# A change to a kernel

A Trainium2 kernel in raw Bass. Each change is traced through the code before it is run; then its result is given, and at the end why.

## The inputs

From the reference program:

~~~python
kernel_name = 'mk_decoder_preln_d1_seqx_r4_095a4c'
~~~

The reference program's inputs, by name, type and shape:

~~~text
x: float32 [4, 1024, 256]
ctx_1024: float32 [4, 77, 256]
L0_attn_qkv_w: float32 [768, 256]
L0_attn_qkv_b: float32 [768]
L0_attn_out_w: float32 [256, 256]
L0_attn_out_b: float32 [256]
L0_xattn_Wq: float32 [256, 256]
L0_xattn_bq: float32 [256]
L0_xattn_Wk: float32 [256, 256]
L0_xattn_bk: float32 [256]
L0_xattn_Wv: float32 [256, 256]
L0_xattn_bv: float32 [256]
L0_xattn_Wo: float32 [256, 256]
L0_xattn_bo: float32 [256]
L0_ffn_W_router: float32 [256, 8]
L0_ffn_b_router: float32 [8]
L0_ffn_W1: float32 [8, 256, 1024]
L0_ffn_b1: float32 [8, 1024]
L0_ffn_W2: float32 [8, 1024, 256]
L0_ffn_b2: float32 [8, 256]
~~~

## The kernel

This version passes the check below. Parts that the changes do not touch are left out, as marked.

~~~python
from collections import Counter
from contextlib import ExitStack
import numpy as np
import concourse.bass as bass
from concourse import mybir
F32 = mybir.dt.float32
F32R = mybir.dt.float32r
F16 = mybir.dt.float16
BF16 = mybir.dt.bfloat16
I32 = mybir.dt.int32
ALU = mybir.AluOpType
ACT = mybir.ActivationFunctionType
AX = mybir.AxisListType
P = 128
NB, S, D = 4, 1024, 256
NH, DH = 16, 16
CTX = 77
NE, FF = 8, 1024
TOPK = 2
EPS = 1e-5
NT = S // P
DC = D // P
FC = FF // P
BANK = 512
NCH = S // BANK
HG = 4
NG = NH // HG
LAST = NB * NG - 1
TOK = NB * S
NTT = TOK // P
NBLK = (TOK * TOPK) // P + NE - 1
REGION = TOK + P
NIDLE = NE - 1
NROW = NE * REGION + NIDLE * P
VW = DH + 1
CT = 32
TOKEN, CODE, SECOND, MORE = range(D, D + 4)
SENT = D + 4
NSUB = S // (2 * P)
NPART = 3
PAIRS = [(0, 0), (0, 1), (0, 2), (1, 0), (1, 1), (2, 0)]
SPECIAL = len(PAIRS) * DH
MAX_ROW = SPECIAL + 4 * NSUB
ROWS = MAX_ROW + NPART
NSET = 3
NSCORE, NMAX, NBACK = 3, 2, 2
AV_BANK = NSCORE + NMAX + NBACK
NPROB = 8
UNITS = HG * NCH * NT
LEAD = 14
PACE_DONE = (4.0, 3.6, 3.6, 4.4)
PACE_NEXT = (2.8, 2.8, 2.8, 0.0)
MOST = 12
NX, NY = 4, 2
WHOLE, FORE, AFT = (0, NT), (0, NT // 2), (NT // 2, NT)
EMPTIED = {"max": "maxed", "max_turn": "nrow", "turn": "turned", "proj": "rest", "vproj": "values",
# ... lines 57 to 59 left out
PARTS = {"proj": (DC, 10), "vproj": (2, 11), "out": (2, 11), "cross": (2, 18), "cross_out": (2, 16), "logits": (2, 12)}
class Plan:
    def __init__(self):
        self.steps = []
        self.rings = {"max": [], "back": []}
        self.place = {}
        self.free = {}
        self.number = {}
        self.counts = Counter()
        self.open = False
    def add(self, *step):
        self.counts[step[0]] += 1
        self.number[step] = self.counts[step[0]]
        self.steps.append(step)
        self.fills(step)
    def fills(self, step):
        if step[0] in EMPTIED and step not in self.place:
            ring = self.ring(step)
            self.place[step] = len(ring)
            ring.append(step)
    def ring(self, step):
        return self.rings["max" if step[0] == "max" else "back"]
    def parts(self, step):
        return PARTS.get(step[0], (1, 0))[0]
    def add_part(self, i, *step):
        self.open = i < self.parts(step) - 1
        if not self.open:
            self.add(*step)
        else:
            self.fills(step)
            self.steps.append(("part", i, *step))
    def upto(self, *step):
        return self.number[step]
    def bank(self, *step):
        if step[0] == "max":
            return NSCORE + self.place[step] % NMAX
        return NSCORE + NMAX + self.place[step] % NBACK
    def emptier(self, *step):
        ring = self.ring(step)
        at = self.place[step] - (NMAX if step[0] == "max" else NBACK)
        return (EMPTIED[ring[at][0]], *ring[at][1:]) if at >= 0 else None
def pause(steps):
    for _ in range(steps):
        yield 0
def plan():
    p = Plan()
    add = p.add
    users = {"done": [None, None], "next": [None, None]}
    def in_parts(*step):
        for i in range(p.parts(step)):
            p.add_part(i, *step)
            if i < p.parts(step) - 1:
                yield PARTS[step[0]][1]
    def layer_norm(which, b, tiles):
        for tt in range(*tiles):
# ... lines 115 to 121 left out
        for tt in range(*tiles):
# ... lines 123 to 125 left out
    def turn(which, b, tiles):
        mine = users["next" if which == "pre" else "done"]
        for c in range(DC):
            for four in range(tiles[0] // 4, tiles[1] // 4):
                if c == 0 and mine[four]:
                    p.free["turned", which, b, c, four] = mine[four]
                add("turn", which, b, c, four)
                add("turned", which, b, c, four)
                yield 6
        yield 0
    def prepare(b):
        yield from layer_norm("pre", b, WHOLE)
        if b + 1 < NB:
            add("fetch_next", b + 1)
        yield from pause(3 if b else 0)
        yield from turn("pre", b, WHOLE)
        while b and now["unit"] < spread_unit.get(NG * b - 1, NB * S) + 16:
            yield 0
        if b == 0:
            add("scale_q")
        for mo in range(DC):
            for a in range(2):
                for ch in range(NCH):
                    yield from in_parts("proj", b, mo, a, ch)
                    for kind in ("high", "rest", "mid", "low"):
                        add(kind, b, mo, a, ch)
                    if a == 1 and ch == NCH - 1:
                        split.add((b, mo))
                        spread_when_ready()
                    yield 10
        for two in range(NT // 2):
            yield from in_parts("vproj", b, two)
            add("values", b, two)
            yield 11
        users["next"][:] = [("vproj", b, NT // 2 - 1)] * NCH
    def context_products():
        add("context_in")
        yield from pause(10)
        for c in range(DC):
            add("c_turn", c)
            add("c_turned", c)
            yield 6
        for which in range(2):
            for mo in range(DC):
                add("kv", which, mo)
                add("kv_made", which, mo)
                yield 14
        for mo in range(DC):
            add("qk", mo)
            add("qk_made", mo)
            yield 14
        add("cb")
        add("cb_made")
        yield 14
        for b in range(NB):
            add("cv", b)
            add("cv_made", b)
            yield 10
        add("fetch", 0)
        users["done"][:] = [("cv", NB - 1)] * NCH
# ... lines 186 to 188 left out
        whole = tiles == WHOLE
        mine = users["done"]
        for tt in range(*tiles):
            add("bias1", b, tt)
        yield from pause(4)
        yield from turn("on", b, tiles)
        for two in twos:
# ... lines 196 to 199 left out
        yield from layer_norm("mid", b, tiles)
        for tt in range(*tiles):
            add("bias2", b, tt)
        yield from pause(4 if whole else 0)
        yield from turn("mid", b, tiles)
# ... lines 205 to 213 left out
        for two in twos:
# ... lines 215 to 233 left out
    def route(b, tiles):
        whole = tiles == WHOLE
# ... lines 236 to 249 left out
        add("rows", b, tiles)
# ... lines 251 to 253 left out
        for tt in range(*tiles):
            for which in range(TOPK):
                add("scatter", b, tt, which)
                yield from pause(2 if whole else 0)
            if tt % 4 == 3:
                yield 0
    def done_batches():
        yield from context_products()
        for b in range(1, NB):
            while now["ended"] < NG * b:
                yield 0
            yield from complete(b - 1, WHOLE)
        while ("on", LAST, 0) not in p.number:
            yield 0
        yield from complete(NB - 1, FORE)
    def next_batches():
        for b in range(1, NB):
            while now["ended"] < NG * (b - 1):
                yield 0
            yield from prepare(b)
    def spread_when_ready():
        while now["spread"] < NB * NG:
            G = now["spread"]
            if (G >= NSET and now["ended"] <= G - NSET) or (G // NG, G % NG * HG // 8) not in split:
                return
            add("spread", G)
            spread_unit[G] = now["unit"]
            now["spread"] += 1
    def row_maxima(G):
        for hh in range(HG):
            for qt in range(NT):
                for kc in range(NCH):
                    add("max", G, hh, qt, kc)
                    add("maxed", G, hh, qt, kc)
                    now["maxima"] += 1
                    yield
        add("nmax", G)
        placing.append(row_place(G))
    def row_place(G):
        yield from pause(3)
        add("max_turn", G)
        yield
        add("nrow", G)
        add("max_rows", G)
    def all_maxima():
        for G in range(1, NB * NG):
            while now["spread"] <= G:
                yield
            yield from row_maxima(G)
    def finish(G, ch):
        add("av", G, ch)
        yield from pause(2)
        add("av_turn", G, ch)
        yield
        add("on", G, ch)
    def step_on(parts):
        if parts and not p.open and next(parts[0], "end") == "end":
            parts.pop(0)
    now = {"unit": 0, "ended": 0, "spread": 0, "maxima": 0}
    placing, closing = [], []
    split, spread_unit = set(), {}
    done = done_batches()
    coming = next_batches()
    opening = prepare(0)
    for _ in range(NT // 2 + 3):
        next(opening)
    add("fill")
    add("specials")
    next(done)
    for _ in opening:
        pass
    add("late_in")
    for i, _ in enumerate(row_maxima(0)):
        if i % 2:
            next(done, None)
    while placing:
        step_on(placing)
    maxima = all_maxima()
# ... lines 332 to 348 left out
    for G in range(NB * NG):
        def unit(ch, kt, hh):
            add("score", G, ch, kt, hh)
            add("exp", G, ch, kt, hh)
            now["unit"] += 1
            late = now["unit"] + UNITS + LEAD - now["maxima"]
            for _ in range(min(late, 2)):
                next(maxima, None)
            step_on(placing)
        waiting = []
        for ch in range(NCH):
            for kt in range(NT):
                for hh in range(HG):
                    unit(ch, kt, hh)
                    if hh == 2 and waiting:
                        c_, k_ = waiting.pop(0)
                        add("attend", G, c_, k_)
# ... lines 366 to 388 left out
PREFETCH = {LAST - 3: [("w1", n) for n in range(5)], LAST - 2: [("w1", n) for n in range(5, 7)],
            LAST - 1: [("w1", 7)] + [("w2", n) for n in range(4)],
            LAST: [("w2", n) for n in range(4, 8)] + [("b1", None), ("b2", None)]}
NWEIGHTS = sum(len(parts) for parts in PREFETCH.values())
def build(nc, t):
    p = plan()
    with ExitStack() as ctx:
        names = ["x0_in0", "x0_in1", "x0_in2", "x0_in3", "x_in", "x_next", "proj_in", "special_in", "special_out", "late_in",
                 "context_in", "max_rows", "stored", "scattered", "idle_zeroed", "weights_in", "added",
                 "first_set", "filled", "chain", "specials_rounded", "q_specials", "k_ones", "slopes_done", "zeroed", "route_in",
                 "zero_at", "blocks_known", "xi_turned", "xiT_made", "act_w1", "dve_w1",
                 "up_fore", "up_aft", "hid_fore", "hid_aft", "down", "yo_made"]
        names += [f"spread{i}_{pair}" for i in range(NSET) for pair in range(HG // 2)]
        names += [f"slots_in{i}" for i in range(NX)]
        names = sorted({*names, *p.counts})
        sem = {n: ctx.enter_context(nc.semaphore(n)) for n in names}
        ps = ctx.enter_context(nc.psum_tensor("ps", [P, 8, BANK], F32))
        dram = lambda name, shape: nc.dram_tensor(name, shape, F32, kind="Internal").ap()
        rows_in = dram("expert_rows", [NROW, SENT])
        kspec_dram = nc.dram_tensor("key_special_rows", [NH * DH, S], BF16, kind="Internal").ap()
        qspec_dram = nc.dram_tensor("query_special_rows", [DH, S], BF16, kind="Internal").ap()
        sb = lambda name, shape, dt=F32: ctx.enter_context(nc.sbuf_tensor(name, shape, dt))
        ident = sb("ident", [P, P])
        steps = sb("steps", [P, P])
        no_rows = sb("no_rows", [P, SENT])
# ... lines 414 to 417 left out
        with ExitStack() as stack:
            sb = lambda name, shape, dt=F32: stack.enter_context(nc.sbuf_tensor(name, shape, dt))
# ... lines 420 to 436 left out
            on = sb("on", [P, NT, D])
# ... lines 438 to 444 left out
            slopes = sb("slopes", [P, NH, P], F16)
            ramps = sb("ramps", [P, 2, P], F16)
# ... lines 447 to 458 left out
            earlier, every = sb("earlier", [P, P]), sb("every", [P, P])
# ... lines 460 to 463 left out
            upto = sb("upto", [P, NT + 1, NE])
# ... lines 465 to 468 left out
        with ExitStack() as stack:
            sb = lambda name, shape, dt=F32: stack.enter_context(nc.sbuf_tensor(name, shape, dt))
# ... lines 471 to 485 left out
        kraw = prob[:, 0:4, :].rearrange("p a n -> p (a n)").rearrange("p (a n) -> p a n", a=2)
        kround = qa[2][:, 0:2, :]
        qraw = on[0:DH, 0:4, :].rearrange("p a n -> p (a n)")
        qround = ka[2][0:DH, 0, :]
        ramp_in = on[:, 4, :].rearrange("p (a n) -> p a n", a=2)
        slope_in = sc[:, 0, 0:NH]
# ... lines 492 to 495 left out
        NC = NB * CTX
# ... lines 497 to 504 left out
        used = 2 * NBLK * NE + NE * NTT
        ended, row = (idle[:, used + i * NBLK:used + (i + 1) * NBLK] for i in range(2))
        pT_of = lambda b, four: av[0:CTX, :] if (b, four) == (NB - 1, NCH - 1) else pT[:, :]
        n_rows = 2 * len(PAIRS) + 1
        spread_in = lambda G: 16 * n_rows * HG // 2 * (G // NSET + 1)
        attend_of = lambda G, ch, kt: (G * NCH + ch) * NT + kt + 1
        unit_of = lambda G, ch, kt, hh: ((G * NCH + ch) * NT + kt) * HG + hh
        n_scatters = lambda b: 16 * TOPK * NT * (b + 1)
# ... lines 513 to 516 left out
        def _(e):
# ... lines 518 to 523 left out
            for kind, *k in p.steps:
# ... lines 525 to 529 left out
                    e.wait_ge(sem["specials_rounded"], 2)
# ... lines 531 to 533 left out
                    e.wait_ge(sem["k_ones"], 1)
                    for i in range(NSET):
                        for hh in range(HG):
                            e.dma_start(qa[i][SPECIAL:MAX_ROW, hh, :], qspec_dram).then_inc(sem["q_specials"], 16)
# ... lines 538 to 546 left out
                    e.wait_ge(sem["zeroed"], 1)
# ... lines 548 to 550 left out
                elif kind == "spread":
                    G, = k
                    b, g, i = G // NG, G % NG, G % NSET
                    mo = g * HG // 8
                    e.wait_ge(sem["high"], p.upto("high", b, mo, 1, NCH - 1))
                    e.wait_ge(sem["mid"], p.upto("mid", b, mo, 1, NCH - 1))
                    e.wait_ge(sem["low"], p.upto("low", b, mo, 1, NCH - 1))
                    if G >= NSET:
                        e.wait_ge(sem["attend"], attend_of(G - NSET, NCH - 1, NT - 1))
                    if G == 0:
                        e.wait_ge(sem["k_ones"], 1)
                        e.wait_ge(sem["special_out"], 32)
                        e.wait_ge(sem["slopes_done"], 1)
                    for hh in range(HG):
                        h = g * HG + hh
                        r = (h % 8) * DH
                        done = sem[f"spread{i}_{hh // 2}"]
                        for j, (of_q, of_k) in enumerate(PAIRS):
                            rows = slice(DH * j, DH * (j + 1))
                            e.dma_start(qa[i][rows, hh, :], split[of_q][0][r:r + DH, mo, :]).then_inc(done, 16)
                            e.dma_start(ka[i][rows, hh, :], split[of_k][1][r:r + DH, mo, :]).then_inc(done, 16)
                        e.dma_start(ka[i][SPECIAL:MAX_ROW, hh, :], kspec_dram[h * DH:(h + 1) * DH, :]).then_inc(done, 16)
                elif kind == "max_rows":
                    G, = k
                    e.wait_ge(sem["nrow"], G + 1)
                    for hh in range(HG):
                        for n in range(NPART):
                            e.dma_start(qa[G % NSET][MAX_ROW + n:MAX_ROW + n + 1, hh, :],
                                        nparts[hh * NT:(hh + 1) * NT, n, :]).then_inc(sem["max_rows"], 16)
                elif kind == "store":
                    b, tiles = k
                    e.wait_ge(sem["add2"], p.upto("add2", b, last_of(tiles) // 2))
                    e.dma_start(out_rows(b)[:, part_of(tiles), :], xr[:, part_of(tiles), :]).then_inc(sem["stored"], 16)
                elif kind == "prefetch" and k[0] in PREFETCH:
                    G, = k
                    for made in range(LAST - NG + 1, LAST + 1):
                        for pair in range(HG // 2):
                            e.wait_ge(sem[f"spread{made % NSET}_{pair}"], spread_in(made))
                    e.wait_ge(sem["attend"], attend_of(G, NCH - 1, NT - 1))
                    for name, n in PREFETCH[G]:
                        if name == "w1":
# ... lines 592 to 613 left out
        def _(e):
            def side_bank(*step, first=True):
                before = p.emptier(*step)
                if before and first:
                    e.wait_ge(sem[before[0]], p.upto(*before))
                return p.bank(*step)
            for kind, *k in p.steps:
# ... lines 621 to 627 left out
                if kind == "score":
                    G, ch, kt, hh = k
                    b, g, i, u = G // NG, G % NG, G % NSET, unit_of(*k)
                    if (ch, kt, hh) == (0, 0, 0):
                        e.wait_ge(sem["max_rows"], 16 * HG * NPART * (G + 1))
                        if g == 0:
                            e.wait_ge(sem["values"], p.upto("values", b, NT // 2 - 1))
                    if u >= NSCORE:
                        e.wait_ge(sem["exp"], u - NSCORE + 1)
                    bank = u % NSCORE
                    m = e.matmul(ps[:, bank, :], ka[i][0:ROWS, hh, kt * P:(kt + 1) * P],
# ... lines 639 to 648 left out
                    e.wait_ge(sem["exp"], unit_of(G, ch, kt, HG - 1) + 1)
# ... lines 650 to 661 left out
                elif kind == "max":
                    G, hh, qt, kc = k
                    g, i = G % NG, G % NSET
                    if (qt, kc) == (0, 0) and hh % 2 == 0:
                        e.wait_ge(sem[f"spread{i}_{hh // 2}"], spread_in(G))
                    if G == 0 and (hh, qt, kc) == (0, 0, 0):
                        e.wait_ge(sem["slopes_done"], 1)
                        e.wait_ge(sem["q_specials"], 16 * NSET * HG)
                    bank = side_bank(kind, *k)
                    m = e.matmul(ps[:, bank, :], qa[i][0:MAX_ROW, hh, qt * P:(qt + 1) * P],
# ... lines 672 to 676 left out
                elif kind == "max_turn":
                    G, = k
# ... lines 679 to 684 left out
                        e.wait_ge(sem["proj_in"], 64)
                    if c == 0 and which == "on":
                        e.wait_ge(sem["on"], p.upto("on", NG * b + NG - 1, four))
# ... lines 688 to 698 left out
                            e.wait_ge(sem["scale_q"], 1)
# ... lines 700 to 717 left out
                            e.wait_ge(sem["late_in"], 7 * 16)
# ... lines 719 to 811 left out
            def turn_block(n):
                e.wait_ge(sem[f"slots_in{n % NX}"], 16 * (n // NX + 1))
                if n:
                    e.wait_ge(sem["xiT_made"], n)
                for c in range(DC):
                    m = e.transpose(ps[:, 0, c * P:(c + 1) * P], xi[n % NX][:, c * P:(c + 1) * P], ident[:, :])
                m.then_inc(sem["xi_turned"], 1)
# ... lines 819 to 832 left out
            def down(n):
                bank = 5 + n % 2
                if n >= 2:
                    e.wait_ge(sem["yo_made"], n - 1)
                for c in range(FC):
                    if c == 0:
                        e.wait_ge(sem["hid_fore"], n + 1)
                    elif c == FC // 2:
                        e.wait_ge(sem["hid_aft"], n + 1)
                    m = e.matmul(ps[:, bank, 0:D], hidT[n % 2][:, c, :], w2[:, bass.ds(expert[n], 1), c, :].rearrange("p a f -> p (a f)"),
                                 start=(c == 0), stop=(c == FC - 1))
                m.then_inc(sem["down"], 1)
# ... lines 845 to 858 left out
        def _(e):
            for kind, *k in p.steps:
# ... lines 861 to 865 left out
                    e.activation(prob[:, u % NPROB, :], ps[:, u % NSCORE, :], ACT.Exp).then_inc(sem["exp"], 1)
# ... lines 867 to 890 left out
                    e.activation(turned_of(which)[:, c, four * BANK:(four + 1) * BANK], ps[:, p.bank("turn", *k), :], ACT.Copy).then_inc(sem["turned"], 1)
                elif kind == "high":
                    b, mo, a, ch = k
                    if (mo, a, ch) == (0, 0, 0):
                        if b == 0:
                            e.wait_ge(sem["scale_q"], 1)
                        for G in range(NG * (b - 1), NG * b) if b else ():
                            for pair in range(HG // 2):
                                e.wait_ge(sem[f"spread{G % NSET}_{pair}"], spread_in(G))
                    e.wait_ge(sem["proj"], p.upto("proj", *k))
                    e.activation(split[0][a][:, mo, ch * BANK:(ch + 1) * BANK], ps[:, p.bank("proj", *k), :], ACT.Identity,
                                 bias=bqk[:, a, mo:mo + 1]).then_inc(sem["high"], 1)
                elif kind == "cross_exp":
                    b, tiles = k
# ... lines 905 to 919 left out
            def copy_block(n):
                e.wait_ge(sem["xi_turned"], n + 1)
                if n >= 2:
                    e.wait_ge(sem["up_aft"], n - 1)
                e.activation(xiT[n % 2][:, :, :].rearrange("p c n -> p (c n)"), ps[:, 0, 0:D], ACT.Copy).then_inc(sem["xiT_made"], 1)
            def pick_weights(n):
                expert[n] = e.value_load(expert_of[0:1, n:n + 1], min_val=0, max_val=NE - 1)
                if n >= 2:
                    e.wait_ge(sem["up_aft"], n - 1)
                e.activation(w1_now[n % 2][:, 0, :], w1[:, bass.ds(expert[n], 1), 0, :].rearrange("p a f -> p (a f)"), ACT.Copy).then_inc(sem["act_w1"], 1)
            def hidden(n):
                e.wait_ge(sem["up_fore"], n + 1)
                if n >= 2:
                    e.wait_ge(sem["down"], n - 1)
                for q in range(FC // 2):
                    m = e.activation(hidT[n % 2][:, q, :], ps[:, 1 + 2 * (n % 2), q * P:(q + 1) * P], ACT.Relu,
                                     bias=b1[:, bass.ds(expert[n], 1), q])
                m.then_inc(sem["hid_fore"], 1)
# ... lines 938 to 954 left out
        def split_rest(e, kind, b, mo, a, ch):
            n, cols = p.upto("rest", b, mo, a, ch), slice(ch * BANK, (ch + 1) * BANK)
            if kind == "mid":
                if (mo, a, ch) == (0, 0, 0) and b:
                    for G in range(NG * (b - 1), NG * b):
                        for pair in range(HG // 2):
                            e.wait_ge(sem[f"spread{G % NSET}_{pair}"], spread_in(G))
                e.wait_ge(sem["rest"], n)
                e.tensor_copy(split[1][a][:, mo, cols], rest_of[n % 2][:, :]).then_inc(sem["mid"], 1)
            else:
                e.wait_ge(sem["mid"], n)
                e.tensor_tensor(split[2][a][:, mo, cols], rest_of[n % 2][:, :], split[1][a][:, mo, cols], ALU.subtract).then_inc(sem["low"], 1)
        @block.vector
        def _(e):
            links = [0]
            def then(ins):
                links[0] += 1
                ins.then_inc(sem["chain"], 1)
                e.wait_ge(sem["chain"], links[0])
            e.memset(minus_half[:, :], -0.5)
            e.memset(ones_row[:, :], 1.0).then_inc(sem["first_set"], 1)
            for kind, *k in p.steps:
                if kind == "maxed":
                    G, hh, qt, kc = k
                    e.wait_ge(sem["max"], p.upto("max", *k))
                    e.tensor_reduce(rmax[:, G % 2, hh * NT + qt, kc:kc + 1], ps[:, p.bank("max", *k), :], AX.X, ALU.max).then_inc(sem["maxed"], 1)
                elif kind == "nmax":
                    G, = k
                    e.wait_ge(sem["maxed"], HG * NT * NCH * (G + 1))
                    e.tensor_reduce(nmax[:, :], rmax[:, G % 2, :, :], AX.X, ALU.max).then_inc(sem["nmax"], 1)
                elif kind == "nrow":
                    G, = k
                    e.wait_ge(sem["max_turn"], G + 1)
                    if G:
                        e.wait_ge(sem["max_rows"], 16 * HG * NPART * G)
                    then(e.tensor_scalar(nrow[:, :], ps[0:HG * NT, p.bank("max_turn", G), 0:P], -1.0, None, ALU.mult))
                    then(e.tensor_copy(nparts[:, 0, :], nrow[:, :]))
                    then(e.tensor_tensor(nrest[:, :], nrow[:, :], nparts[:, 0, :], ALU.subtract))
                    then(e.tensor_copy(nparts[:, 1, :], nrest[:, :]))
                    e.tensor_tensor(nparts[:, 2, :], nrest[:, :], nparts[:, 1, :], ALU.subtract).then_inc(sem["nrow"], 1)
                elif kind == "on":
                    G, ch = k
# ... lines 997 to 1001 left out
                        e.wait_ge(sem["on"], p.upto("on", G, ch) - 1)
# ... lines 1003 to 1007 left out
                        rden[:, :].rearrange("p (t h) -> p t h", h=HG).unsqueeze(3).broadcast_to([P, 4, HG, DH]), ALU.mult).then_inc(sem["on"], 1)
# ... lines 1009 to 1028 left out
                elif kind == "shift":
# ... lines 1030 to 1032 left out
                    i = lane(which)
                    e.scalar_tensor_tensor(out=shift2[i][:, part], in0=mv2[i][:, part, 0], scalar=-1.0, in1=rstd2[i][:, part],
                                           op0=ALU.mult, op1=ALU.mult).then_inc(sem["shift"], 1)
                elif kind == "fill":
                    e.memset(vt[0][:, :, :], 1.0)
                    e.memset(vt[1][:, :, :], 1.0).then_inc(sem["filled"], 1)
                    for i in range(NSET):
                        m = e.memset(ka[i][SPECIAL:P, :, :], 1.0)
                    m.then_inc(sem["k_ones"], 1)
                elif kind == "specials":
                    e.wait_ge(sem["special_in"], 64)
                    e.wait_ge(sem["proj_in"], 64)
                    e.tensor_copy(kround, kraw).then_inc(sem["specials_rounded"], 1)
                    e.tensor_copy(qround, qraw).then_inc(sem["specials_rounded"], 1)
                    e.tensor_copy(ramps[:, :, :], ramp_in)
                    for h in range(NH):
                        m = e.tensor_scalar(slopes[:, h, :], ident[:, :], slope_in[:, h:h + 1], None, ALU.mult)
                    m.then_inc(sem["slopes_done"], 1)
                elif kind == "scale_q":
                    e.wait_ge(sem["proj_in"], 64)
                    e.tensor_scalar(wqkv[:, :, 0:D], wqkv[:, :, 0:D], DH ** -0.5, None, ALU.mult)
                    then(e.tensor_scalar(bqk[:, 0, :], bqk[:, 0, :], DH ** -0.5, None, ALU.mult))
                    e.engine_nop().then_inc(sem["scale_q"], 1)
                elif kind == "rest":
                    b, mo, a, ch = k
                    n = p.upto("rest", *k)
                    e.wait_ge(sem["high"], p.upto("high", *k))
                    if n > 2:
                        e.wait_ge(sem["low"], n - 2)
                    e.scalar_tensor_tensor(out=rest_of[n % 2][:, :], in0=ps[:, p.bank("proj", *k), :], scalar=bqk[:, a, mo:mo + 1],
                                           in1=split[0][a][:, mo, ch * BANK:(ch + 1) * BANK], op0=ALU.add, op1=ALU.subtract).then_inc(sem["rest"], 1)
                elif kind in ("mid", "low") and k[0] == 0:
                    split_rest(e, kind, *k)
                elif kind == "values":
                    b, two = k
                    e.wait_ge(sem["vproj"], p.upto("vproj", *k))
                    if two == 0:
                        if b < 2:
                            e.wait_ge(sem["filled"], 1)
                        else:
                            e.wait_ge(sem["attend"], attend_of(NG * (b - 1) - 1, NCH - 1, NT - 1))
# ... lines 1074 to 1126 left out
                    e.wait_ge(sem["late_in"], 7 * 16)
# ... lines 1128 to 1131 left out
                    e.tensor_scalar(no_rows[:, TOKEN:TOKEN + 1].bitcast(I32), steps[:, P - 1:P], float(TOK), None, ALU.add).then_inc(sem["zeroed"], 1)
# ... lines 1133 to 1141 left out
                    def pick(which, src):
                        then(e.tensor_reduce(top[which][:, part], src[:, part, :], AX.X, ALU.max))
                        then(e.tensor_tensor(tmp[:, part, :], src[:, part, :], bc(top[which][:, part]), ALU.is_equal))
                        then(e.tensor_tensor(tmp[:, part, :], tmp[:, part, :], be(pick_order[:, :]), ALU.mult))
                        then(e.tensor_reduce(first[:, part], tmp[:, part, :], AX.X, ALU.max))
                        then(e.tensor_tensor(chosen[which][:, part, :], bc(first[:, part]), be(pick_order[:, :]), ALU.is_equal))
# ... lines 1148 to 1186 left out
                        e.tensor_tensor(xn[:, part, MORE], top[0][:, part], top[1][:, part], ALU.subtract).then_inc(sem["rows"], 1)
# ... lines 1188 to 1208 left out
            def pick_weights(n):
                expert[n] = e.value_load(expert_of[0:1, n:n + 1], min_val=0, max_val=NE - 1)
                if n >= 2:
                    e.wait_ge(sem["up_aft"], n - 1)
                e.tensor_copy(w1_now[n % 2][:, 1, :], w1[:, bass.ds(expert[n], 1), 1, :].rearrange("p a f -> p (a f)")).then_inc(sem["dve_w1"], 1)
            def hidden(n):
                e.wait_ge(sem["up_aft"], n + 1)
                if n >= 2:
                    e.wait_ge(sem["down"], n - 1)
                for q in range(FC // 2):
                    f = FC // 2 + q
                    m = e.tensor_scalar(hidT[n % 2][:, f, :], ps[:, 2 + 2 * (n % 2), q * P:(q + 1) * P],
                                        b1[:, bass.ds(expert[n], 1), f], 0.0, ALU.add, ALU.max)
                m.then_inc(sem["hid_aft"], 1)
            def weigh_block(n):
                y, w, bw, x = yo[n % NY], weight[n % NY], bias[n % NY], xi[n % NX]
                e.wait_ge(sem[f"slots_in{n % NX}"], 16 * (n // NX + 1))
                if n >= NY:
                    e.wait_ge(sem["added"], 16 * (n - NY + 1))
                then(e.scalar_tensor_tensor(out=w[:, :], in0=x[:, CODE:CODE + 1], scalar=code_of[:, n:n + 1], in1=x[:, MORE:MORE + 1],
                                            op0=ALU.is_equal, op1=ALU.mult))
                then(e.tensor_tensor(w[:, :], w[:, :], x[:, SECOND:SECOND + 1], ALU.add))
                then(e.tensor_scalar(bw[:, :], b2_all[:, bass.ds(expert[n], 1), :].rearrange("p a f -> p (a f)"), w[:, :], None, ALU.mult))
                e.wait_ge(sem["down"], n + 1)
                e.scalar_tensor_tensor(out=y[:, :], in0=ps[:, 5 + n % 2, 0:D], scalar=w[:, :], in1=bw[:, :],
                                       op0=ALU.mult, op1=ALU.add).then_inc(sem["yo_made"], 1)
# ... lines 1235 to 1249 left out
        def _(e):
            for kind, *k in p.steps:
                if kind == "rstd":
                    which, b, tiles = k
                    part = part_of(tiles)
                    if which == "pre" and b == 0:
                        e.wait_ge(sem["first_set"], 1)
                    e.wait_ge(sem["aggr"], p.upto("aggr", *k))
                    i = lane(which)
                    e.tensor_tensor(rstd2[i][:, part], varp2[i][:, part], minus_half[:, part], ALU.pow).then_inc(sem["rstd"], 1)
                elif kind in ("mid", "low") and k[0]:
                    split_rest(e, kind, *k)
                elif kind == "fetch_next":
                    b, = k
                    e.wait_ge(sem["norm"], p.upto("norm", "pre", b - 1, NT - 1))
                    e.dma_start(xr_next[:, :, :], x_rows(b)).then_inc(sem["x_next"], 16)
# ... lines 1266 to 1283 left out
                        e.wait_ge(sem["late_in"], 7 * 16)
                    e.tensor_tensor(xr[:, tt, :], xr[:, tt, :], bo_all[:, :], ALU.add).then_inc(sem["bias1"], 1)
                elif kind == "bias2":
                    b, tt = k
                    if tt % 4 == 0:
                        e.wait_ge(sem["norm"], p.upto("norm", "mid", b, NT - 1 if b < NB - 1 else tt + 3))
                    e.tensor_tensor(xr[:, tt, :], xr[:, tt, :], xbo_all[:, :], ALU.add).then_inc(sem["bias2"], 1)
                elif kind == "scatter":
                    b, tt, which = k
                    tiles = WHOLE if b < NB - 1 else (FORE, AFT)[tt // 4]
                    if (tt, which) == (tiles[0], 0):
                        e.wait_ge(sem["rows"], p.upto("rows", b, tiles))
                    e.indirect_dma_start(rows_in, bass.IndirectOffsetOnAxis(ap=slot[which][:, b * NT + tt:b * NT + tt + 1], axis=0),
                                         xn[:, tt, :], None).then_inc(sem["scattered"], 16)
            e.wait_ge(sem["weights_in"], 16 * NWEIGHTS)
            e.wait_ge(sem["scattered"], n_scatters(NB - 1))
# ... lines 1300 to 1309 left out
def constants():
    slopes = 0.5 ** np.arange(NH)
# ... lines 1312 to 1324 left out
    ramps = np.stack([-2.0 * np.maximum(0, p - f), -2.0 * np.maximum(0, f - p)]) / 16.0
    first = np.tile(np.arange(P, dtype=np.float32)[None, :] * P, (P, 1))
# ... lines 1327 to 1336 left out
def kernel(**inputs):
# ... lines 1338 to 1357 left out
    t = {k: nc.dram_tensor("in_" + k, v.shape, mybir.dt.from_np(v.dtype), kind="ExternalInput").ap()
         for k, v in arrays.items()}
    t["out"] = nc.dram_tensor("out", [TOK + P, D], F32, kind="ExternalOutput").ap()
# ... lines 1361 to 1364 left out
~~~

## The check

Each version is built for the chip and then run in the instruction-level simulator with its race detector on. The run must end, and the outputs must be finite and agree with the reference within bounds. A version can fail by a data race, a semaphore race, a deadlock, NaN or inf, wrong values, a read of memory that it has not written, or a refusal by the build. The simulator fills memory that was never written with NaN and refuses most reads of bytes that still belong to an earlier tile.

## Change 1, to the kernel above

~~~diff
--- before.py
+++ after.py
@@ -42,6 +42,7 @@
 SPECIAL = len(PAIRS) * DH
 MAX_ROW = SPECIAL + 4 * NSUB
 ROWS = MAX_ROW + NPART
+TWO_ONES = float(np.array(0x3F803F80, np.uint32).view(np.float32))
 NSET = 3
 NSCORE, NMAX, NBACK = 3, 2, 2
 AV_BANK = NSCORE + NMAX + NBACK
@@ -49,7 +50,7 @@
 UNITS = HG * NCH * NT
 LEAD = 14
 PACE_DONE = (4.0, 3.6, 3.6, 4.4)
-PACE_NEXT = (2.8, 2.8, 2.8, 0.0)
+PACE_NEXT = (2.4, 2.4, 2.4, 0.0)
 MOST = 12
 NX, NY = 4, 2
 WHOLE, FORE, AFT = (0, NT), (0, NT // 2), (NT // 2, NT)
@@ -66,6 +67,7 @@
         self.free = {}
         self.number = {}
         self.counts = Counter()
+        self.after = {}
         self.open = False
     def add(self, *step):
         self.counts[step[0]] += 1
@@ -139,8 +141,6 @@
             add("fetch_next", b + 1)
         yield from pause(3 if b else 0)
         yield from turn("pre", b, WHOLE)
-        while b and now["unit"] < spread_unit.get(NG * b - 1, NB * S) + 16:
-            yield 0
         if b == 0:
             add("scale_q")
         for mo in range(DC):
@@ -149,15 +149,24 @@
                     yield from in_parts("proj", b, mo, a, ch)
                     for kind in ("high", "rest", "mid", "low"):
                         add(kind, b, mo, a, ch)
-                    if a == 1 and ch == NCH - 1:
-                        split.add((b, mo))
-                        spread_when_ready()
                     yield 10
+            if b:
+                staging.append(stage_out(b, mo))
+            else:
+                for _ in stage_out(b, mo):
+                    pass
+                yield 0
         for two in range(NT // 2):
             yield from in_parts("vproj", b, two)
             add("values", b, two)
             yield 11
         users["next"][:] = [("vproj", b, NT // 2 - 1)] * NCH
+    def stage_out(b, mo):
+        yield from pause(5)
+        add("stage", b, mo)
+        yield from pause(4)
+        split.add((b, mo))
+        spread_when_ready()
     def context_products():
         add("context_in")
         yield from pause(10)
@@ -254,6 +263,8 @@
         for tt in range(*tiles):
             for which in range(TOPK):
                 add("scatter", b, tt, which)
+                if whole:
+                    p.after["scatter", b, tt, which] = p.counts["exp"]
                 yield from pause(2 if whole else 0)
             if tt % 4 == 3:
                 yield 0
@@ -277,7 +288,6 @@
             if (G >= NSET and now["ended"] <= G - NSET) or (G // NG, G % NG * HG // 8) not in split:
                 return
             add("spread", G)
-            spread_unit[G] = now["unit"]
             now["spread"] += 1
     def row_maxima(G):
         for hh in range(HG):
@@ -310,8 +320,8 @@
         if parts and not p.open and next(parts[0], "end") == "end":
             parts.pop(0)
     now = {"unit": 0, "ended": 0, "spread": 0, "maxima": 0}
-    placing, closing = [], []
-    split, spread_unit = set(), {}
+    placing, closing, staging = [], [], []
+    split = set()
     done = done_batches()
     coming = next_batches()
     opening = prepare(0)
@@ -320,12 +330,13 @@
     add("fill")
     add("specials")
     next(done)
+    while not split:
+        next(opening)
+    add("late_in")
+    for i, _ in enumerate(row_maxima(0)):
+        next(done if i % 2 else opening, None)
     for _ in opening:
         pass
-    add("late_in")
-    for i, _ in enumerate(row_maxima(0)):
-        if i % 2:
-            next(done, None)
     while placing:
         step_on(placing)
     maxima = all_maxima()
@@ -355,6 +366,7 @@
             for _ in range(min(late, 2)):
                 next(maxima, None)
             step_on(placing)
+            step_on(staging)
         waiting = []
         for ch in range(NCH):
             for kt in range(NT):
@@ -395,10 +407,10 @@
     with ExitStack() as ctx:
         names = ["x0_in0", "x0_in1", "x0_in2", "x0_in3", "x_in", "x_next", "proj_in", "special_in", "special_out", "late_in",
                  "context_in", "max_rows", "stored", "scattered", "idle_zeroed", "weights_in", "added",
-                 "first_set", "filled", "chain", "specials_rounded", "q_specials", "k_ones", "slopes_done", "zeroed", "route_in",
+                 "first_set", "filled", "chain", "specials_rounded", "q_specials", "k_ones", "staged0", "staged1", "slopes_done", "zeroed", "route_in",
                  "zero_at", "blocks_known", "xi_turned", "xiT_made", "act_w1", "dve_w1",
                  "up_fore", "up_aft", "hid_fore", "hid_aft", "down", "yo_made"]
-        names += [f"spread{i}_{pair}" for i in range(NSET) for pair in range(HG // 2)]
+        names += [f"spread{i}" for i in range(NSET)]
         names += [f"slots_in{i}" for i in range(NX)]
         names = sorted({*names, *p.counts})
         sem = {n: ctx.enter_context(nc.semaphore(n)) for n in names}
@@ -407,6 +419,7 @@
         rows_in = dram("expert_rows", [NROW, SENT])
         kspec_dram = nc.dram_tensor("key_special_rows", [NH * DH, S], BF16, kind="Internal").ap()
         qspec_dram = nc.dram_tensor("query_special_rows", [DH, S], BF16, kind="Internal").ap()
+        stage = nc.dram_tensor("parts_of_rows", [2, 2, NPART, D, S], BF16, kind="Internal").ap()
         sb = lambda name, shape, dt=F32: ctx.enter_context(nc.sbuf_tensor(name, shape, dt))
         ident = sb("ident", [P, P])
         steps = sb("steps", [P, P])
@@ -505,8 +518,8 @@
         used = 2 * NBLK * NE + NE * NTT
         ended, row = (idle[:, used + i * NBLK:used + (i + 1) * NBLK] for i in range(2))
         pT_of = lambda b, four: av[0:CTX, :] if (b, four) == (NB - 1, NCH - 1) else pT[:, :]
-        n_rows = 2 * len(PAIRS) + 1
-        spread_in = lambda G: 16 * n_rows * HG // 2 * (G // NSET + 1)
+        spread_in = lambda G: 16 * (2 * len(PAIRS) + 1) * (G // NSET + 1)
+        staged_in = lambda b: 16 * 2 * NPART * (b + 1)
         attend_of = lambda G, ch, kt: (G * NCH + ch) * NT + kt + 1
         unit_of = lambda G, ch, kt, hh: ((G * NCH + ch) * NT + kt) * HG + hh
         n_scatters = lambda b: 16 * TOPK * NT * (b + 1)
@@ -552,31 +565,36 @@
                     G, = k
                     b, g, i = G // NG, G % NG, G % NSET
                     mo = g * HG // 8
-                    e.wait_ge(sem["high"], p.upto("high", b, mo, 1, NCH - 1))
-                    e.wait_ge(sem["mid"], p.upto("mid", b, mo, 1, NCH - 1))
-                    e.wait_ge(sem["low"], p.upto("low", b, mo, 1, NCH - 1))
+                    e.wait_ge(sem[f"staged{mo}"], staged_in(b))
                     if G >= NSET:
                         e.wait_ge(sem["attend"], attend_of(G - NSET, NCH - 1, NT - 1))
                     if G == 0:
                         e.wait_ge(sem["k_ones"], 1)
                         e.wait_ge(sem["special_out"], 32)
                         e.wait_ge(sem["slopes_done"], 1)
-                    for hh in range(HG):
-                        h = g * HG + hh
-                        r = (h % 8) * DH
-                        done = sem[f"spread{i}_{hh // 2}"]
-                        for j, (of_q, of_k) in enumerate(PAIRS):
-                            rows = slice(DH * j, DH * (j + 1))
-                            e.dma_start(qa[i][rows, hh, :], split[of_q][0][r:r + DH, mo, :]).then_inc(done, 16)
-                            e.dma_start(ka[i][rows, hh, :], split[of_k][1][r:r + DH, mo, :]).then_inc(done, 16)
-                        e.dma_start(ka[i][SPECIAL:MAX_ROW, hh, :], kspec_dram[h * DH:(h + 1) * DH, :]).then_inc(done, 16)
+                    heads = slice(g * HG * DH, (g + 1) * HG * DH)
+                    by_row = lambda rows: rows.rearrange("(h d) n -> d h n", d=DH)
+                    for j, (of_q, of_k) in enumerate(PAIRS):
+                        rows = slice(DH * j, DH * (j + 1))
+                        e.dma_start(qa[i][rows, :, :], by_row(stage[b % 2, 0, of_q, heads, :])).then_inc(sem[f"spread{i}"], 16)
+                        e.dma_start(ka[i][rows, :, :], by_row(stage[b % 2, 1, of_k, heads, :])).then_inc(sem[f"spread{i}"], 16)
+                    e.dma_start(ka[i][SPECIAL:MAX_ROW, :, :], by_row(kspec_dram[heads, :])).then_inc(sem[f"spread{i}"], 16)
+                elif kind == "stage":
+                    b, mo = k
+                    e.wait_ge(sem["high"], p.upto("high", b, mo, 1, NCH - 1))
+                    e.wait_ge(sem["mid"], p.upto("mid", b, mo, 1, NCH - 1))
+                    e.wait_ge(sem["low"], p.upto("low", b, mo, 1, NCH - 1))
+                    if b >= 2 and mo == 0:
+                        for G in range(NG * (b - 2), NG * (b - 1)):
+                            e.wait_ge(sem[f"spread{G % NSET}"], spread_in(G))
+                    for n in range(NPART):
+                        for a in range(2):
+                            e.dma_start(stage[b % 2, a, n, mo * P:(mo + 1) * P, :], split[n][a][:, mo, :]).then_inc(sem[f"staged{mo}"], 16)
                 elif kind == "max_rows":
                     G, = k
                     e.wait_ge(sem["nrow"], G + 1)
-                    for hh in range(HG):
-                        for n in range(NPART):
-                            e.dma_start(qa[G % NSET][MAX_ROW + n:MAX_ROW + n + 1, hh, :],
-                                        nparts[hh * NT:(hh + 1) * NT, n, :]).then_inc(sem["max_rows"], 16)
+                    for n in range(NPART):
+                        e.dma_start(qa[G % NSET][MAX_ROW + n:MAX_ROW + n + 1, :, :], nparts[:, n, :]).then_inc(sem["max_rows"], 16)
                 elif kind == "store":
                     b, tiles = k
                     e.wait_ge(sem["add2"], p.upto("add2", b, last_of(tiles) // 2))
@@ -584,8 +602,7 @@
                 elif kind == "prefetch" and k[0] in PREFETCH:
                     G, = k
                     for made in range(LAST - NG + 1, LAST + 1):
-                        for pair in range(HG // 2):
-                            e.wait_ge(sem[f"spread{made % NSET}_{pair}"], spread_in(made))
+                        e.wait_ge(sem[f"spread{made % NSET}"], spread_in(made))
                     e.wait_ge(sem["attend"], attend_of(G, NCH - 1, NT - 1))
                     for name, n in PREFETCH[G]:
                         if name == "w1":
@@ -629,7 +646,7 @@
                     G, ch, kt, hh = k
                     b, g, i, u = G // NG, G % NG, G % NSET, unit_of(*k)
                     if (ch, kt, hh) == (0, 0, 0):
-                        e.wait_ge(sem["max_rows"], 16 * HG * NPART * (G + 1))
+                        e.wait_ge(sem["max_rows"], 16 * NPART * (G + 1))
                         if g == 0:
                             e.wait_ge(sem["values"], p.upto("values", b, NT // 2 - 1))
                     if u >= NSCORE:
@@ -662,8 +679,8 @@
                 elif kind == "max":
                     G, hh, qt, kc = k
                     g, i = G % NG, G % NSET
-                    if (qt, kc) == (0, 0) and hh % 2 == 0:
-                        e.wait_ge(sem[f"spread{i}_{hh // 2}"], spread_in(G))
+                    if (hh, qt, kc) == (0, 0, 0):
+                        e.wait_ge(sem[f"spread{i}"], spread_in(G))
                     if G == 0 and (hh, qt, kc) == (0, 0, 0):
                         e.wait_ge(sem["slopes_done"], 1)
                         e.wait_ge(sem["q_specials"], 16 * NSET * HG)
@@ -891,12 +908,10 @@
                     e.activation(turned_of(which)[:, c, four * BANK:(four + 1) * BANK], ps[:, p.bank("turn", *k), :], ACT.Copy).then_inc(sem["turned"], 1)
                 elif kind == "high":
                     b, mo, a, ch = k
-                    if (mo, a, ch) == (0, 0, 0):
-                        if b == 0:
-                            e.wait_ge(sem["scale_q"], 1)
-                        for G in range(NG * (b - 1), NG * b) if b else ():
-                            for pair in range(HG // 2):
-                                e.wait_ge(sem[f"spread{G % NSET}_{pair}"], spread_in(G))
+                    if (mo, a, ch) == (0, 0, 0) and b == 0:
+                        e.wait_ge(sem["scale_q"], 1)
+                    if (a, ch) == (0, 0) and b:
+                        e.wait_ge(sem[f"staged{mo}"], staged_in(b - 1))
                     e.wait_ge(sem["proj"], p.upto("proj", *k))
                     e.activation(split[0][a][:, mo, ch * BANK:(ch + 1) * BANK], ps[:, p.bank("proj", *k), :], ACT.Identity,
                                  bias=bqk[:, a, mo:mo + 1]).then_inc(sem["high"], 1)
@@ -955,10 +970,8 @@
         def split_rest(e, kind, b, mo, a, ch):
             n, cols = p.upto("rest", b, mo, a, ch), slice(ch * BANK, (ch + 1) * BANK)
             if kind == "mid":
-                if (mo, a, ch) == (0, 0, 0) and b:
-                    for G in range(NG * (b - 1), NG * b):
-                        for pair in range(HG // 2):
-                            e.wait_ge(sem[f"spread{G % NSET}_{pair}"], spread_in(G))
+                if (a, ch) == (0, 0) and b:
+                    e.wait_ge(sem[f"staged{mo}"], staged_in(b - 1))
                 e.wait_ge(sem["rest"], n)
                 e.tensor_copy(split[1][a][:, mo, cols], rest_of[n % 2][:, :]).then_inc(sem["mid"], 1)
             else:
@@ -971,6 +984,9 @@
                 links[0] += 1
                 ins.then_inc(sem["chain"], 1)
                 e.wait_ge(sem["chain"], links[0])
+            for i in range(NSET):
+                m = e.memset(ka[i][SPECIAL:P, :, :].bitcast(F32), TWO_ONES)
+            m.then_inc(sem["k_ones"], 1)
             e.memset(minus_half[:, :], -0.5)
             e.memset(ones_row[:, :], 1.0).then_inc(sem["first_set"], 1)
             for kind, *k in p.steps:
@@ -986,7 +1002,7 @@
                     G, = k
                     e.wait_ge(sem["max_turn"], G + 1)
                     if G:
-                        e.wait_ge(sem["max_rows"], 16 * HG * NPART * G)
+                        e.wait_ge(sem["max_rows"], 16 * NPART * G)
                     then(e.tensor_scalar(nrow[:, :], ps[0:HG * NT, p.bank("max_turn", G), 0:P], -1.0, None, ALU.mult))
                     then(e.tensor_copy(nparts[:, 0, :], nrow[:, :]))
                     then(e.tensor_tensor(nrest[:, :], nrow[:, :], nparts[:, 0, :], ALU.subtract))
@@ -1033,21 +1049,10 @@
                     i = lane(which)
                     e.scalar_tensor_tensor(out=shift2[i][:, part], in0=mv2[i][:, part, 0], scalar=-1.0, in1=rstd2[i][:, part],
                                            op0=ALU.mult, op1=ALU.mult).then_inc(sem["shift"], 1)
-                elif kind == "fill":
-                    e.memset(vt[0][:, :, :], 1.0)
-                    e.memset(vt[1][:, :, :], 1.0).then_inc(sem["filled"], 1)
-                    for i in range(NSET):
-                        m = e.memset(ka[i][SPECIAL:P, :, :], 1.0)
-                    m.then_inc(sem["k_ones"], 1)
                 elif kind == "specials":
                     e.wait_ge(sem["special_in"], 64)
-                    e.wait_ge(sem["proj_in"], 64)
                     e.tensor_copy(kround, kraw).then_inc(sem["specials_rounded"], 1)
                     e.tensor_copy(qround, qraw).then_inc(sem["specials_rounded"], 1)
-                    e.tensor_copy(ramps[:, :, :], ramp_in)
-                    for h in range(NH):
-                        m = e.tensor_scalar(slopes[:, h, :], ident[:, :], slope_in[:, h:h + 1], None, ALU.mult)
-                    m.then_inc(sem["slopes_done"], 1)
                 elif kind == "scale_q":
                     e.wait_ge(sem["proj_in"], 64)
                     e.tensor_scalar(wqkv[:, :, 0:D], wqkv[:, :, 0:D], DH ** -0.5, None, ALU.mult)
@@ -1061,7 +1066,7 @@
                         e.wait_ge(sem["low"], n - 2)
                     e.scalar_tensor_tensor(out=rest_of[n % 2][:, :], in0=ps[:, p.bank("proj", *k), :], scalar=bqk[:, a, mo:mo + 1],
                                            in1=split[0][a][:, mo, ch * BANK:(ch + 1) * BANK], op0=ALU.add, op1=ALU.subtract).then_inc(sem["rest"], 1)
-                elif kind in ("mid", "low") and k[0] == 0:
+                elif kind in ("mid", "low") and k[0:2] == [0, 0]:
                     split_rest(e, kind, *k)
                 elif kind == "values":
                     b, two = k
@@ -1257,8 +1262,18 @@
                     e.wait_ge(sem["aggr"], p.upto("aggr", *k))
                     i = lane(which)
                     e.tensor_tensor(rstd2[i][:, part], varp2[i][:, part], minus_half[:, part], ALU.pow).then_inc(sem["rstd"], 1)
-                elif kind in ("mid", "low") and k[0]:
+                elif kind in ("mid", "low") and k[0:2] != [0, 0]:
                     split_rest(e, kind, *k)
+                elif kind == "fill":
+                    e.memset(vt[0][:, :, :], 1.0)
+                    e.memset(vt[1][:, :, :], 1.0).then_inc(sem["filled"], 1)
+                elif kind == "specials":
+                    e.wait_ge(sem["special_in"], 64)
+                    e.wait_ge(sem["proj_in"], 64)
+                    e.tensor_copy(ramps[:, :, :], ramp_in)
+                    for h in range(NH):
+                        m = e.tensor_scalar(slopes[:, h, :], ident[:, :], slope_in[:, h:h + 1], None, ALU.mult)
+                    m.then_inc(sem["slopes_done"], 1)
                 elif kind == "fetch_next":
                     b, = k
                     e.wait_ge(sem["norm"], p.upto("norm", "pre", b - 1, NT - 1))
@@ -1293,6 +1308,8 @@
                     tiles = WHOLE if b < NB - 1 else (FORE, AFT)[tt // 4]
                     if (tt, which) == (tiles[0], 0):
                         e.wait_ge(sem["rows"], p.upto("rows", b, tiles))
+                    if (kind, *k) in p.after:
+                        e.wait_ge(sem["exp"], p.after[kind, *k])
                     e.indirect_dma_start(rows_in, bass.IndirectOffsetOnAxis(ap=slot[which][:, b * NT + tt:b * NT + tt + 1], axis=0),
                                          xn[:, tt, :], None).then_inc(sem["scattered"], 16)
             e.wait_ge(sem["weights_in"], 16 * NWEIGHTS)
~~~

### Trace

1. Diff in order.
   - `TWO_ONES`: a float constant. `PACE_NEXT` goes to 2.4. `p.after`: a new dict.
   - `prepare`: the unit wait goes, and `stage_out` adds "stage" before a spread is allowed.
   - Scatter: a new `exp` wait when `whole`.
   - Opening: interleaved with `row_maxima(0)`; `late_in` moves earlier; `step_on(staging)` runs per unit.
   - Semaphores: `staged0`, `staged1` and one `spread{i}` per set. DRAM `stage` [2,2,3,256,1024] BF16.
   - SP spread reads DRAM; "stage" writes it; `max_rows` uses three DMAs instead of twelve.
   - PE, ACT and DVE thresholds follow. `high` and `mid` wait on `staged{mo}`.
   - DVE: the `ka` memset moves to the front.
   - GPSIMD: takes `fill`, part of `specials`, and `mid`/`low` for all but (b, mo) = (0, 0).

2. Constant and memset. `ka[i][SPECIAL:P, :, :].bitcast(F32)` covers partitions 96 to 127, a quadrant start. 0x3F803F80 is two BF16 ones, and it is a finite fp32, so the written bits are exact. `ka` matches BF16 `kspec_dram` through its DMA. Score reads rows up to ROWS = 115; rows 112 to 114 are these ones. `qround` is `ka[2]` rows 0 to 15, disjoint. SP still waits `k_ones` 1, so the earlier write only helps.

3. Staging counts. `stage` issues 3 x 2 = 6 DMAs per (b, mo): 96 on `staged{mo}`. `staged_in(0)` = 96 and `staged_in(3)` = 384. Spread issues 2*6+1 = 13 DMAs: 208 on `spread{i}`; `spread_in(0)` = 208, `spread_in(15)` = 16*13*6 = 1248. Set 0 serves G = 0, 3, 6, 9, 12, 15, six times. Both agree.

4. Can a later increment satisfy a `staged` wait early? Stage (b+1, mo) waits for `high` of batch b+1, whose first tile on ACT waits `staged{mo}` at `staged_in(b)`. Increments of b+1 therefore begin only after all six of b landed. For `spread{i}`, spread G+3 waits `attend` of G, which follows `max` G, which waited the whole 208. The DMA page's warning about two in-flight DMAs sharing a semaphore is met, since each wait takes the full total of a phase.

5. Overwriting. `split[0]` is rewritten by `high` (b, mo) after `staged_in(b - 1)`; `split[1]` by `mid` with its own wait; `split[2]` by `low`, which waits `mid` >= n on the same engine, so it inherits that wait. DRAM slot b%2 is rewritten at b >= 2 after all four spreads of b-2. The mo = 1 stage has no wait of its own but stands later on the same SP queue, behind that wait. Those spreads are planned: `prepare(b)` begins at `ended` >= 4(b-1), so G up to 4(b-1)-1 has been spread.

6. Shapes. `stage[b % 2, 0, of_q, heads, :]` is 64 x 1024; "(h d) n -> d h n" gives [16, 4, 1024], as does `qa[i][rows, :, :]`. Row mo*128 + (h%8)*16 equals h*16, so head rows agree. `kspec_dram[heads, :]` likewise fills 16 rows. For `max_rows`, [1, 4, 1024] takes [32, 128]: partition hh*8+qt goes to hh*1024 + qt*128, the same order as the old four pieces. Partition is dim 0 alone on both sides. Counts: 48 per G, used in score and `nrow`.

7. Does interleaving break a PSUM group or the two-bank back ring? `next(done if i % 2 else opening, None)` ignores `p.open`. Proj part 0 takes place n, exactly one `done` step follows and takes at most n+1 (other bank), then part 1 and its `rest`. The next `done` step takes n+2, whose emptier is that `rest`, already planned. Two `done` placements inside one open group would deadlock, but strict alternation gives only one, and `placing` is not stepped in this loop. Opening has about 17 yields left against 32 even turns, so it ends here, and `spread` 2 enters the plan. In that stretch `done` runs only context products, without parts.

8. Split of `mid`/`low` between engines. Tiles 1 to 4 are on DVE, 5 to 8 on GPSIMD. Can GPSIMD's fifth increment stand in for DVE's fourth when SP waits `low` >= 4? GPSIMD `mid` 5 waits `rest` >= 5, and `rest` 5 sits behind `low` 4 on DVE, a strict FIFO. `low` 4 itself waits `mid` >= 4. `rest` 7 waits `low` >= 5, which also guards `rest_of`. Ordered. GPSIMD operands are SBUF, so its PSUM ban is not touched.

9. `fill` and `specials` on GPSIMD. `values` waits `filled` before writing `vt`. `slopes` and `ramps` are read by `max` after `slopes_done`, and spread 0 waits it too. `ramp_in` lies in `on`, whose overwriting follows `max` through PE. `slope_in` lies in `sc`; its writers are left out, though in `complete` they would follow group 3. DVE drops `proj_in`, yet `kraw` and `qraw` are special inputs; that the four `special_in` DMAs fill them rests on omitted lines. GPSIMD keeps both waits for `ident`.

10. Scatter wait. `p.after[...] = p.counts["exp"]` names only `exp` steps already planned, whose visible needs come earlier in the plan. GPSIMD therefore waits for something that cannot wait for this scatter. One engine increments `exp`. The key `(kind, *k)` matches.

11. Plan progress. `stage_out` for b >= 1 needs about ten free units out of 64 per group; the open span of a proj part is short. Proj and vproj cost about 250 and turns 24; whether a pace of 2.4 finishes `prepare` within four groups depends partly on omitted pacing lines. `late_in` moves ahead of vproj; its destinations are left out. `prefetch` waits all spreads, which follow all stages, so `split` is free then.

12. Weighing. No printed line leaves an access open. The riskiest new access is the reuse of DRAM `stage` slots by b >= 2, closed by `e.wait_ge(sem[f"spread{G % NSET}"], spread_in(G))` on SP. Next is the interleaved opening, closed by alternation. Residual doubt sits in omitted destinations of `late_in` and `special_in`, and in `sc`. The forecast is that the version passes.

Verdict before the run: it passes the check (chance of passing: 79 in 100).

### Result

The version passed the check. It also gave the right result on a Trainium2 chip.

## Why change 1 passed

A near version failed with a data race:

~~~text
RaceCondition: Serialization hazard (Pool instruction with Q7 core 6 writing SBUF partitions 96-111 then Pool instruction with Q7 core 0 writing SBUF partitions 96-111): the earlier instruction is Pool instruction #8 and engine Pool is only synchronized with Pool instructions through #4 when the current instruction issues; two Q7 cores both reading, or both writing, the same 16 SBUF partitions at the same time can corrupt data and hang the Pool engine (seen on trn2 hardware). Make the Pool engine wait for the earlier instruction's completion before it issues the current one.
Earlier instruction:
[cut]
~~~

From that version to this one:

~~~diff
--- before.py
+++ after.py
@@ -43,4 +43,5 @@
 MAX_ROW = SPECIAL + 4 * NSUB
 ROWS = MAX_ROW + NPART
+TWO_ONES = float(np.array(0x3F803F80, np.uint32).view(np.float32))
 NSET = 3
 NSCORE, NMAX, NBACK = 3, 2, 2
@@ -984,4 +985,7 @@
                 ins.then_inc(sem["chain"], 1)
                 e.wait_ge(sem["chain"], links[0])
+            for i in range(NSET):
+                m = e.memset(ka[i][SPECIAL:P, :, :].bitcast(F32), TWO_ONES)
+            m.then_inc(sem["k_ones"], 1)
             e.memset(minus_half[:, :], -0.5)
             e.memset(ones_row[:, :], 1.0).then_inc(sem["first_set"], 1)
@@ -1046,4 +1050,8 @@
                     e.scalar_tensor_tensor(out=shift2[i][:, part], in0=mv2[i][:, part, 0], scalar=-1.0, in1=rstd2[i][:, part],
                                            op0=ALU.mult, op1=ALU.mult).then_inc(sem["shift"], 1)
+                elif kind == "specials":
+                    e.wait_ge(sem["special_in"], 64)
+                    e.tensor_copy(kround, kraw).then_inc(sem["specials_rounded"], 1)
+                    e.tensor_copy(qround, qraw).then_inc(sem["specials_rounded"], 1)
                 elif kind == "scale_q":
                     e.wait_ge(sem["proj_in"], 64)
@@ -1260,12 +1268,7 @@
                     e.memset(vt[0][:, :, :], 1.0)
                     e.memset(vt[1][:, :, :], 1.0).then_inc(sem["filled"], 1)
-                    for i in range(NSET):
-                        m = e.memset(ka[i][SPECIAL:P, :, :], 1.0)
-                    m.then_inc(sem["k_ones"], 1)
                 elif kind == "specials":
                     e.wait_ge(sem["special_in"], 64)
                     e.wait_ge(sem["proj_in"], 64)
-                    e.tensor_copy(kround, kraw).then_inc(sem["specials_rounded"], 1)
-                    e.tensor_copy(qround, qraw).then_inc(sem["specials_rounded"], 1)
                     e.tensor_copy(ramps[:, :, :], ramp_in)
                     for h in range(NH):
~~~

The easiest place to break is Pool work that changes start partition. In the near version "fill" on Pool ran `e.memset(vt[1][:, :, :], 1.0)` and then `e.memset(ka[i][SPECIAL:P, :, :], 1.0)`, with no Pool wait between them.

SPECIAL is 6 * 16 = 96. Q7 cores count from an operand's start partition, so core 0 of the `ka` memset writes partitions 96-111. Core 6 of an instruction starting at partition 0 writes the same sixteen. Those are the message's cores and partitions. The later of the pair is a `ka` memset, the only printed Pool operand of the near version that starts at partition 96. The earlier is likely a `vt` memset; the message's instruction listing is cut. Different tensors do not help: the message's rule concerns two cores on the same partitions. The GPSIMD page adds that consecutive Pool instructions are no barrier between cores.

The passing version writes these rows from the Vector queue: `e.memset(ka[i][SPECIAL:P, :, :].bitcast(F32), TWO_ONES)`. The printed Pool operands left in "fill", "specials" and `split_rest` are full-partition slices, so core k stays on the same partitions. The original kernel was protected because "fill" sat under `@block.vector`.

The DRAM staging holds by its own waits: `staged_in(b - 1)` before `split` is rewritten, and `spread_in(G)` before a `stage` slot is reused.

The trace in hindsight. Recounted: 96 per `staged{mo}` phase, 208 per spread, 1248 at G = 15, 17 yields left in `opening` against 32 even turns, and 248 pace units for the projections.

Steps 3 to 8 close the staging, reuse, shape and bank-ring risks with printed lines. The gap is in steps 8 and 9: work moving to Pool was checked for waits and for PSUM, but not for start partitions. Step 2 met partition 96, but in a memset on the Vector queue, where the Q7 cores play no part. The traced version does not hold the near version's hazard, but the trace did not establish that.

Step 9 (`sc`, `kraw`) and step 11 (pacing, `late_in`) rested on left-out lines. The pass shows that these caused no detected fault in the version run.

To carry over. When compute instructions move to the Pool queue, list the start partition of every operand there: neighbours with different starts can put different Q7 cores on the same sixteen partitions, and if both read or both write them, they need a completion wait or an explicit drain between them, or another engine.
